# Retimed preamble of the gated mixture kernel (weight splitting, bias offsets, load order, norm shifts) and a separate schedule for the second chunk's routing work inside the first chunk

A Trainium2 kernel in raw Bass, reviewed for correctness before it was run.

## The reference

~~~python
import numpy as np
import jax
import jax.numpy as jnp
def _softmax(x, axis=-1):
    return jax.nn.softmax(x, axis=axis)
def _gelu(x):
    return jax.nn.gelu(x, approximate=True)
def _silu(x):
    return jax.nn.silu(x)
def _sigmoid(x):
    return jax.nn.sigmoid(x)
def _layernorm(x, axis=-1, eps=1e-05):
    m = jnp.mean(x, axis=axis, keepdims=True)
    v = jnp.var(x, axis=axis, keepdims=True)
    return (x - m) / jnp.sqrt(v + eps)
def _scatter_add(tgt, idx, src, axis=0):
    return tgt.at[idx].add(src)
def _segment_sum(src, seg, n):
    return jax.ops.segment_sum(src, seg, n)
kernel_name = 'mk_flamingo_gated_d1_seqx_r8_f64d92'
def setup_inputs(seed: int=0):
    np.random.seed(seed)
    _w = jnp.asarray
    def _rec_inputs():
        import jax
        import jax.numpy as jnp
        _rk = jax.random.key(seed)
        x = 7.22e-05 + 1 * jax.random.normal(jax.random.fold_in(_rk, 1), (32, 128, 128), jnp.float32)
        _lenS = 128 - jax.random.randint(jax.random.fold_in(_rk, 7), (32,), 0, max(1, 128 // 4) + 1, jnp.int32)
        _lenS2 = 128 - jax.random.randint(jax.random.fold_in(_rk, 8), (32,), 0, max(1, 128 // 4) + 1, jnp.int32)
        itok_S_0_31 = jax.random.randint(jax.random.fold_in(_rk, 11), (128,), 0, 32, jnp.int32)
        _ctx_1024P = jax.random.normal(jax.random.fold_in(_rk, 12), (32, 16, 128), jnp.float32)
        _ctx_1024c = jax.random.dirichlet(jax.random.fold_in(_rk, 512), 0.3 * jnp.ones((16,), jnp.float32), (32, 128))
        _ctx_1024t = jnp.einsum('bsk,bkd->bsd', _ctx_1024c, _ctx_1024P)
        _ctx_1024t = _ctx_1024t * jax.lax.rsqrt(jnp.mean(jnp.square(_ctx_1024t)) + 1e-12) * 0.953939
        ctx_1024 = 0.000121155 + 1.00018 * (_ctx_1024t + 0.3 * jax.random.normal(jax.random.fold_in(_rk, 612), (32, 128, 128), jnp.float32))
        _g = jax.random.normal(jax.random.fold_in(_rk, 9001), (2, 1), jnp.float32)
        _g = jnp.sign(_g) * jnp.maximum(jnp.abs(_g), 1.0) + (_g == 0) * 1.0
        g_xattn = _g[0]
        g_ffn = _g[1]
        return (x, itok_S_0_31, ctx_1024, g_xattn, g_ffn)
    x, itok_S_0_31, ctx_1024, g_xattn, g_ffn = _rec_inputs()
    def _L0_xattn_setup():
        import jax, jax.numpy as jnp
        import numpy as np
        NUM_LAYERS = 32
        IN_SIZE = 128
        OUT_SIZE = 128
        B, S = (32, 32)
        key = jax.random.key(seed)
        k1, k2, k3 = jax.random.split(key, 3)
        x = jax.random.normal(k1, (B, S, IN_SIZE), dtype=jnp.float32)
        layer_idx = jax.random.randint(k2, (S,), 0, NUM_LAYERS, dtype=jnp.int32)
        weight = jax.random.normal(k3, (NUM_LAYERS, OUT_SIZE, IN_SIZE), dtype=jnp.float32)
        return {'x': x, 'layer_idx': layer_idx, 'weight': weight}
    _L0_xattn_all = _L0_xattn_setup()
    _L0_xattn_in = {k: v for k, v in _L0_xattn_all.items() if k in ()}
    del _L0_xattn_all
    def _L0_ffn_setup():
        import jax, jax.numpy as jnp
        import numpy as np
        B, L, D = (2, 256, 128)
        E = 15
        H = D * 1
        K = 3
        T = 1.0
        key = jax.random.key(seed)
        ks = jax.random.split(key, 12)
        s = 0.02
        return {'x': jax.random.normal(ks[0], (B, L, D), dtype=jnp.float32), 'router_W': jax.random.normal(ks[1], (D, E), dtype=jnp.float32) * s, 'router_b': jnp.zeros((E,), dtype=jnp.float32), 'sW1': jax.random.normal(ks[2], (D, H), dtype=jnp.float32) * s, 'sb1': jnp.zeros((H,), dtype=jnp.float32), 'sW2': jax.random.normal(ks[3], (H, D), dtype=jnp.float32) * s, 'sb2': jnp.zeros((D,), dtype=jnp.float32), 'eW1': jax.random.normal(ks[4], (E, D, H), dtype=jnp.float32) * s, 'eb1': jnp.zeros((E, H), dtype=jnp.float32), 'eW2': jax.random.normal(ks[5], (E, H, D), dtype=jnp.float32) * s, 'eb2': jnp.zeros((E, D), dtype=jnp.float32)}
    _L0_ffn_all = _L0_ffn_setup()
    _L0_ffn_in = {k: v for k, v in _L0_ffn_all.items() if k in ('router_W', 'router_b', 'sW1', 'sb1', 'sW2', 'sb2', 'eW1', 'eb1', 'eW2', 'eb2')}
    del _L0_ffn_all
    return {'x': x, 'itok_S_0_31': itok_S_0_31, 'ctx_1024': ctx_1024, 'g_xattn': g_xattn, 'g_ffn': g_ffn, 'L0_ffn_router_W': _L0_ffn_in['router_W'], 'L0_ffn_router_b': _L0_ffn_in['router_b'], 'L0_ffn_sW1': _L0_ffn_in['sW1'], 'L0_ffn_sb1': _L0_ffn_in['sb1'], 'L0_ffn_sW2': _L0_ffn_in['sW2'], 'L0_ffn_sb2': _L0_ffn_in['sb2'], 'L0_ffn_eW1': _L0_ffn_in['eW1'], 'L0_ffn_eb1': _L0_ffn_in['eb1'], 'L0_ffn_eW2': _L0_ffn_in['eW2'], 'L0_ffn_eb2': _L0_ffn_in['eb2']}
def reference(x, itok_S_0_31, ctx_1024, g_xattn, g_ffn, L0_ffn_router_W, L0_ffn_router_b, L0_ffn_sW1, L0_ffn_sb1, L0_ffn_sW2, L0_ffn_sb2, L0_ffn_eW1, L0_ffn_eb1, L0_ffn_eW2, L0_ffn_eb2):
    import jax
    import jax.numpy as jnp
    def _L0_xattn_ref(x, layer_idx, weight):
        import jax, jax.numpy as jnp
        import numpy as np
        NUM_LAYERS = 32
        IN_SIZE = 128
        OUT_SIZE = 128
        B, S = (32, 32)
        w = weight[layer_idx]
        return jnp.einsum('bsd,sod->bso', x, w)
    def _L0_ffn_ref(x, router_W, router_b, sW1, sb1, sW2, sb2, eW1, eb1, eW2, eb2):
        import jax, jax.numpy as jnp
        import numpy as np
        B, L, D = (2, 256, 128)
        E = 15
        H = D * 1
        K = 3
        T = 1.0
        b, l, d = x.shape
        n = b * l
        xt = x.reshape(n, d)
        shared = jax.nn.relu(xt @ sW1 + sb1) @ sW2 + sb2
        logits = xt @ router_W + router_b
        probs = jax.nn.softmax(logits / T, axis=-1)
        top_p, top_i = jax.lax.top_k(probs, K)
        cw = jnp.zeros((n, E), dtype=probs.dtype)
        cw = cw.at[jnp.arange(n)[:, None], top_i].set(top_p)
        h = jax.nn.relu(jnp.einsum('nd,edh->neh', xt, eW1) + eb1)
        ye = jnp.einsum('neh,ehd->ned', h, eW2) + eb2
        routed = jnp.einsum('ned,ne->nd', ye, cw)
        return (shared + routed).reshape(b, l, d)
    x = x + jnp.tanh(g_xattn[0]) * _L0_xattn_ref(_layernorm(x, axis=-1), itok_S_0_31, ctx_1024)
    x = x + jnp.tanh(g_ffn[0]) * _L0_ffn_ref(_layernorm(x, axis=-1), L0_ffn_router_W, L0_ffn_router_b, L0_ffn_sW1, L0_ffn_sb1, L0_ffn_sW2, L0_ffn_sb2, L0_ffn_eW1, L0_ffn_eb1, L0_ffn_eW2, L0_ffn_eb2)
    return x
_drawn_inputs = setup_inputs
def setup_inputs(seed=0):
    import zlib
    import numpy as np
    out = dict(_drawn_inputs(seed))
    spreads = {'L0_ffn_router_b': (0.0, 0.8),
     'L0_ffn_sb1': (0.0, 0.8),
     'L0_ffn_sb2': (0.0, 0.661),
     'L0_ffn_eb1': (0.0, 0.8),
     'L0_ffn_eb2': (0.0, 0.8)}
    factors = {'L0_ffn_router_W': 8.0,
     'L0_ffn_sW1': 8.0,
     'L0_ffn_sW2': 8.0,
     'L0_ffn_eW1': 8.0,
     'L0_ffn_eW2': 8.0}
    for name, (base, spread) in spreads.items():
        noise = np.random.default_rng([zlib.crc32(name.encode()), seed]).standard_normal(out[name].shape)
        drawn = base * np.exp(spread * noise) if base else spread * noise
        out[name] = jnp.asarray(drawn.astype(out[name].dtype))
    for name, factor in factors.items():
        out[name] = (out[name] * factor).astype(out[name].dtype)
    return out
~~~

## The kernel before

This version passed the check below.

Parts that the change does not touch are left out, as marked.

~~~python
import numpy as np
import concourse.bass as bass
from concourse import mybir
from contextlib import ExitStack
F32 = mybir.dt.float32
F32R = mybir.dt.float32r
I32 = mybir.dt.int32
ALU = mybir.AluOpType
ACT = mybir.ActivationFunctionType
AX = mybir.AxisListType
EPS = 1e-5
TOPK = 3
def count(chunk, per, plus=0):
    k, r = chunk
    return k * (2 * per) + (r * per + plus)
def count_slot(chunk, per):
    k, r = chunk
    return k * per + ((r // 2 + 1) * per)
def held(eng, name, value):
    if isinstance(value, int):
        return value
    reg = eng.alloc_register(name)
    eng.reg_mov(reg, value)
    return reg
def before(chunk, n=1):
    return (chunk[0], chunk[1] - n)
def after(chunk):
    return (chunk[0], chunk[1] + 1)
def gated_moe_block(nc, x, itok, ctx_w, g_xattn, g_ffn, router_W, router_b, sW1, sb1, sW2, sb2,
                    eW1, eb1, eW2, eb2, out):
    NB, S, D = x.shape
    NMAT = ctx_w.shape[0]
    E = router_W.shape[1]
    NE = E + 1
    Q = 4
    TI = 4
    CS = Q * TI
    C = CS * NB
    NCHUNK = S // CS
    P = 128
    H = sW1.shape[1]
    assert D == P and H == P and NB == 32 and NCHUNK % 2 == 0
    NZ = 4
    NT = 8
    LAG = 5
    A_USUAL = dict(N1=0, T1=3, XT=3, CR=5, AX=6, S2=7, RS=9, NM=10, N2=10)
    B_USUAL = dict(T2=0, H2=0, LO=1, RT=2, SH=3, EX=3, CH=4, T3=7, CG=7)
    TY, YC, AY = 6, LAG - 1, 7
    def plan(c, last=NCHUNK):
        one, two = after(c), after(after(c))
        return [(one, B_USUAL)] * (last > 1) + [(two, A_USUAL)] * (last > 2)
    CTX_LOADS = 4
    CTX_PE, CTX_ACT, CTX_DVE = 6, 4, 2
    HALF = (NCHUNK - 2) * TI // 2
    CG = 4
    GROUP = [range(0, 2), range(2, 6), range(6, 10), range(10, 15)]
    PADK = TOPK + 5
    EW = E + 5
    DVE_LO = [1, 6, 10, 15]
    POOL_LO = [u for u in range(NE) if u not in DVE_LO]
    def lo_count(chunk, u, mine):
        return count(chunk, len(mine), len([v for v in mine if v <= u]))
    ctx = ExitStack()
    with ctx:
        def sb(name, shape, dt=F32):
            return ctx.enter_context(nc.sbuf_tensor(name, shape, dt))
        def ps(name, shape):
            return ctx.enter_context(nc.psum_tensor(name, shape, F32))
        def sem(name):
            return ctx.enter_context(nc.semaphore(name))
        scratch = nc.dram_tensor("gates_scratch", (NCHUNK, E, C), F32, kind="Internal").ap()
        ident = sb("ident", [P, P])
        ctxT = sb("ctxT", [P, NMAT, P])
        W1h, W1l = sb("W1h", [P, NE, H], F32R), sb("W1l", [P, NE, H], F32R)
        W2h, W2l = sb("W2h", [P, NE, D], F32R), sb("W2l", [P, NE, D], F32R)
        W2n = sb("W2n", [P, NE, D])
        rWs = sb("rWs", [P, 2, NE], F32R)
        rW = sb("rW", [P, NE])
# ... lines 79 to 81 left out
        b1rows, b2rows, offrows = sb("b1rows", [NE, H]), sb("b2rows", [NE, D]), sb("offrows", [NE, D])
        b1T, nb1T, offT = sb("b1T", [P, NE]), sb("nb1T", [P, NE]), sb("offT", [P, NE])
        NTILE = NCHUNK * TI
        xs = sb("xs", [P, NTILE, D])
# ... lines 86 to 90 left out
        x2l = [sb(f"x2l{p}", [P, C], F32R) for p in range(2)]
        stats1, mv1 = sb("stats1", [P, NTILE, 6]), sb("mv1", [P, NTILE, 2])
        veps1, rstd1, nmr1 = sb("veps1", [P, NTILE]), sb("rstd1", [P, NTILE]), sb("nmr1", [P, NTILE])
        stats2, mv2 = sb("stats2", [P, TI, 6]), sb("mv2", [P, TI, 2])
        veps2, rstd2, nmr2 = sb("veps2", [P, TI]), sb("rstd2", [P, TI]), sb("nmr2", [P, TI])
        mhalf = sb("mhalf", [P, NTILE])
        lg = sb("lg", [P, TI, E])
# ... lines 98 to 114 left out
        W1n = early[:, NMAT * P:NMAT * P + NE * H].rearrange("p (e h) -> p e h", e=NE)
        z = [ps(f"z{n}", [P, C]) for n in range(NZ)]
        y = ps("y", [P, C])
        tp = ps("tp", [P, C])
        att = ps("att", [P, C])
        misc = ps("misc", [P, C])
        s_idx, s_gate, s_bias, s_w1, s_w2, s_rw = (sem(n) for n in
            ("idx_loaded", "g_loaded", "bias_loaded", "W1_loaded", "W2_loaded", "router_loaded"))
        s_ctx = [sem(f"ctx_loaded{n}") for n in range(CTX_LOADS)]
        s_x = [sem("x_first_loaded"), sem("x_second_loaded"), sem("x_rest_loaded")]
        s_wg = [sem(f"gathered{p}") for p in range(2)]
        s_scr = sem("gates_written")
        s_cwb = [sem(f"gates_spread{g}") for g in range(CG)]
        s_out = [sem(f"out_stored{p}") for p in range(2)]
        s_ident, s_idv, s_idxok, s_rwpad, s_tg = (sem(n) for n in
            ("ident_made", "idx_step", "idx_ready", "router_padded", "tanh_ready"))
        s_ctp, s_ctA, s_ctD = sem("ctx_transposed"), sem("ctx_copied_scalar"), sem("ctx_copied_vector")
        s_b1T, s_b1c, s_off, s_offc, s_offT, s_offr = (sem(n) for n in
            ("b1_transposed", "b1_copied", "off_summed", "off_copied", "off_transposed", "off_ready"))
        s_whi, s_wlo, s_w2lo, s_wrest = (sem(n) for n in ("W_hi_made", "W1_lo_made", "W2_lo_made", "rW_split"))
# ... lines 135 to 150 left out
        LOOPS = (NCHUNK - 4) // 2
        TAIL = [(LOOPS, 1), (LOOPS, 2), (LOOPS, 3)]
        def load_x(eng, c0, c1, loaded, quarters=range(Q)):
            for q in quarters:
                rows = x.rearrange("b (c q i) d -> q b c (i d)", q=Q, i=TI)[q, :, c0:c1, :]
# ... lines 156 to 158 left out
        def _(sp):
            def matrices_of(c):
                k, r = c
                return nc.values_load_multi_w_load_instructions(
                    idx[0:1, bass.ds(k * (2 * CS) + r * CS, CS)], engines=(sp.engine,), min_val=0, max_val=NMAT - 1,
                    skip_runtime_bounds_check_because="brought into range on the chip")[1]
# ... lines 165 to 175 left out
            def write_gates(c):
                k, r = c
                sp.wait_ge(s_cwT, count(c, 1, 1))
                sp.dma_start(scratch[bass.ds(k * 2 + r, 1), :, :].rearrange("a e c -> (a e) c"),
                             cwT[r % 2][0:E, :]).then_inc(s_scr, 16)
            def spread_gates(c, groups=range(CG)):
                k, r = c
                if groups[0] == 0:
                    written = held(sp, f"written{r}", count(c, 16, 16))
                used = [held(sp, f"used{r}_{g}", count(before(c), NE, GROUP[g][-1] + 2)) if r >= 1 else 0
                        for g in groups]
                if r == 0:
# ... lines 188 to 196 left out
                    sp.dma_start(cwB[:, es[0]:es[-1] + 1, :].rearrange("p e c -> p (e c)"),
                                 src.partition_broadcast(P)).then_inc(s_cwb[g], 16)
            def store(c):
                k, r = c
                sp.wait_ge(s_fin, count(c, 1, 1))
                for q in range(Q):
                    rows = out[:, bass.ds(k * (2 * CS) + (r * CS + TI * q), TI), :]
                    sp.dma_start(rows.rearrange("b i d -> b (i d)"),
                                 ob[r % 2][32 * q:32 * q + 32, :, :].rearrange("p i d -> p (i d)"))\
                      .then_inc(s_out[r % 2], 16)
            load_x(sp, 0, 1, s_x[0], range(0, 2))
            per = NMAT // CTX_LOADS
            for n in range(CTX_LOADS):
                sp.dma_start(ctxn[:, n * per:(n + 1) * per, :],
                             ctx_w[n * per:(n + 1) * per].rearrange("m o d -> o m d")).then_inc(s_ctx[n], 16)
            sp.dma_start(b1rows[0:E, :], eb1).then_inc(s_bias, 16)
            sp.dma_start(b1rows[E:NE, :], sb1.rearrange("(a n) -> a n", a=1)).then_inc(s_bias, 16)
            sp.dma_start(b2rows[0:E, :], eb2).then_inc(s_bias, 16)
            sp.dma_start(b2rows[E:NE, :], sb2.rearrange("(a n) -> a n", a=1)).then_inc(s_bias, 16)
            sp.dma_start(rW[:, 0:E], router_W).then_inc(s_rw, 16)
            sp.dma_start(rb[:, :], router_b.partition_broadcast(P)).then_inc(s_rw, 16)
            sp.dma_start(W1n[:, 0, :], sW1).then_inc(s_w1, 16)
            sp.dma_start(W1n[:, 1:NE, :], eW1.rearrange("e d h -> d e h")).then_inc(s_w1, 16)
            load_x(sp, 1, 2, s_x[1])
            load_x(sp, 2, NCHUNK, s_x[2])
            sp.dma_start(W2n[:, 0, :], sW2).then_inc(s_w2, 16)
            sp.dma_start(W2n[:, 1:NE, :], eW2.rearrange("e h d -> h e d")).then_inc(s_w2, 16)
            sp.wait_ge(s_idxok, 1)
            gather((0, 1), matrices_of((0, 1)))
            at = matrices_of((0, 2))
            write_gates((0, 0))
            spread_gates((0, 0))
            gather((0, 2), at)
            def beside(c, left=NCHUNK):
                if left > 3:
                    at = matrices_of(after(after(after(c))))
                    gather(after(after(after(c))), at, range(0, CS // 2))
                if c[1] > 0:
                    store(before(c))
                if left > 1:
                    write_gates(after(c))
                    spread_gates(after(c), range(0, CG - 1))
                if left > 3:
                    gather(after(after(after(c))), at, range(CS // 2, CS))
                if left > 1:
                    spread_gates(after(c), range(CG - 1, CG))
            beside((0, 0))
            with sp.Fori(0, LOOPS) as k:
                for r in (1, 2):
                    beside((k, r))
            for n, c in enumerate(TAIL[:-1]):
                beside(c, len(TAIL) - n)
            store(before(TAIL[-1]))
            store(TAIL[-1])
            for p in range(2):
                sp.wait_ge(s_out[p], 16 * Q * (NCHUNK // 2))
        @block.gpsimd
        def _(pool):
            pool.memset(ident[:, :], 0.0).then_inc(s_ident, 1)
            pool.wait_ge(s_ident, 1)
            pool.affine_select(out=ident[:, :], in_=ident[:, :], compare_op=ALU.not_equal, fill=1.0,
                               base=0, pattern=[[-1, P]], channel_multiplier=1).then_inc(s_ident, 1)
            pool.memset(cw[:, :, E:NE], 1.0).then_inc(s_fill, 1)
            pool.memset(pr[:, :, E:EW], -1.0).then_inc(s_fill, 1)
            pool.memset(mhalf[:, :], -0.5).then_inc(s_mh, 1)
            pool.memset(xnT0[:, :, :, :], 0.0).then_inc(s_zero, 1)
            pool.wait_ge(s_mh, 1)
            def rsqrt(veps, rstd, ve, rsd, turn):
                pool.wait_ge(ve, turn)
                pool.tensor_tensor(rstd, veps, mhalf[:, 0:veps.shape[-1]], ALU.pow).then_inc(rsd, 1)
            rsqrt(veps1[:, 0:TI], rstd1[:, 0:TI], s_ve, s_rs1, 1)
            rsqrt(veps1[:, TI:2 * TI], rstd1[:, TI:2 * TI], s_ve, s_rs1, 2)
            rsqrt(veps2[:, :], rstd2[:, :], s_ve2, s_rs2, 1)
            rsqrt(veps1[:, 2 * TI:2 * TI + HALF], rstd1[:, 2 * TI:2 * TI + HALF], s_ve, s_rs1, 3)
            half = NE // 2
            for m in range(2):
                pool.wait_ge(s_whi, m + 3)
                sl = slice(m * half, (m + 1) * half)
                pool.tensor_tensor(W2l[:, sl, :], W2n[:, sl, :], W2h[:, sl, :].bitcast(F32),
                                   ALU.subtract).then_inc(s_w2lo, 1)
            rsqrt(veps2[:, :], rstd2[:, :], s_ve2, s_rs2, 2)
            rsqrt(veps1[:, 2 * TI + HALF:NTILE], rstd1[:, 2 * TI + HALF:NTILE], s_ve, s_rs1, 4)
            def experts(c, todo):
                for u in range(NE):
                    for f, at in todo:
                        if at.get("RS") == u:
                            rsqrt(veps2[:, :], rstd2[:, :], s_ve2, s_rs2, count(f, 1, 1))
                    if u not in POOL_LO:
                        continue
                    n = u % NT
                    pool.wait_ge(s_hi, count(c, NE, u + 1))
                    if c[1] > 0 or u >= NT:
                        pool.wait_ge(s_h2, count(c, NE, u + 1 - NT))
                    pool.tensor_tensor(tl[n][:, :], t[n], th[n][:, :].bitcast(F32),
                                       ALU.subtract).then_inc(s_loP, 1)
            experts((0, 0), plan((0, 0)))
            with pool.Fori(0, LOOPS) as k:
                for r in (1, 2):
                    experts((k, r), plan((k, r)))
            for n, c in enumerate(TAIL):
                experts(c, plan(c, len(TAIL) - n))
        @block.tensor
        def _(pe):
            def product(ps_out, wh, wl, xh, xl, start, stop, inc=None):
                nc.tensor.matmul(ps_out, wh, xh, start=start, stop=False)
                nc.tensor.matmul(ps_out, wh, xl, start=False, stop=False)
                return nc.tensor.matmul(ps_out, wl, xh, start=False, stop=stop)
            def transpose_xn(c):
                if c[1] > 1:
# ... lines 306 to 313 left out
            def cross(c):
                pe.wait_ge(s_e1, count(c, 1, 1))
                if c[1] % 2:
                    pe.wait_ge(s_wg[1], count_slot(c, 16 * CS))
                else:
                    pe.wait_ge(s_wg[0], count_slot(before(c, 2), 16 * CS))
                pe.wait_ge(s_x1, count(c, 1))
# ... lines 321 to 347 left out
            def router(c):
# ... lines 349 to 355 left out
                for i in range(TI):
                    sl = slice(i * P, (i + 1) * P)
                    nc.tensor.matmul(misc[:, i * 2 * NE:(i + 1) * 2 * NE], x2h[p][:, sl],
                                     rWs[:, :, :].rearrange("p h e -> p (h e)"), start=True, stop=False)
                    mm = nc.tensor.matmul(misc[:, i * 2 * NE:i * 2 * NE + NE], x2l[p][:, sl], rWs[:, 0, :],
                                          start=False, stop=True)
                mm.then_inc(s_lg, 1)
            def transpose_gates(c, more=True):
                pe.wait_ge(s_cw, count(c, 1, 1))
                bank = att if c[1] > 0 else tp
                if more and c[1] > 0:
                    pe.wait_ge(s_x1, count(c, 1, 2))
# ... lines 368 to 370 left out
            def first(c, u):
                p = c[1] % 2
                if u == 0:
                    pe.wait_ge(s_x2l, count(c, 1, 1))
                if c[1] == 0 and u == NZ - 1:
                    pe.wait_ge(s_offr, 1)
                if c[1] > 0 or u >= NZ:
                    pe.wait_ge(s_a, count(c, NE, u + 1 - NZ))
                product(z[u % NZ][:, :], W1h[:, u, :], W1l[:, u, :], x2h[p][:, :], x2l[p][:, :],
                        True, True).then_inc(s_z, 1)
            def second(c, u):
# ... lines 382 to 385 left out
                if u in POOL_LO:
                    pe.wait_ge(s_loP, lo_count(c, u, POOL_LO))
                else:
                    pe.wait_ge(s_loD, lo_count(c, u, DVE_LO))
                product(y[:, :], W2h[:, u, :], W2l[:, u, :], th[n][:, :], tl[n][:, :],
                        u == 0, False).then_inc(s_h2, 1)
            def finish_y(c):
# ... lines 393 to 400 left out
            def transpose_ctx(m):
                pe.wait_ge(s_ctx[m * CTX_LOADS * TI // NMAT], 16)
                if m >= NZ:
                    pe.wait_ge(s_ctD if m % 2 else s_ctA, (m - NZ) // 2 + 1)
                for i in range(TI):
                    mm = nc.tensor.transpose(z[m % NZ][:, i * P:(i + 1) * P], ctxn[:, m * TI + i, :], ident[:, :])
                mm.then_inc(s_ctp, 1)
            pe.wait_ge(s_ident, 2)
            for m in range(CTX_PE):
                transpose_ctx(m)
            transpose_xn((0, 0))
            for m in range(CTX_PE, NMAT // TI):
                transpose_ctx(m)
            pe.wait_ge(s_bias, 64)
            nc.tensor.transpose(misc[:, 0:NE], b1rows[:, :], ident[0:NE, 0:NE]).then_inc(s_b1T, 1)
            pe.wait_ge(s_idxok, 1)
            at = nc.values_load_multi_w_load_instructions(
                idx[0:1, 0:CS], engines=(pe.engine,), min_val=0, max_val=NMAT - 1,
                skip_runtime_bounds_check_because="brought into range on the chip")[1]
            cross_first()
            def offsets(es):
                for e in es:
                    mm = nc.tensor.matmul(z[NZ - 1][:, e:e + 1], W2n[:, (e + 1) % NE, :], b1T[:, e:e + 1],
                                          start=True, stop=True)
                return mm
            pe.wait_ge(s_w2, 32)
            pe.wait_ge(s_b1c, 2)
            transpose_xn((0, 1))
            offsets(range(0, NE // 2))
            transpose_xn2((0, 0))
            offsets(range(NE // 2, NE)).then_inc(s_off, 1)
            router((0, 0))
            pe.wait_ge(s_offc, 1)
            nc.tensor.transpose(z[NZ - 1][0:NE, 0:P], offT[:, :], ident[:, :]).then_inc(s_offT, 1)
            cross((0, 1))
            transpose_gates((0, 0))
            pe.wait_ge(s_wlo, 2)
            def experts(c, todo, left=NCHUNK):
                for u in range(NE):
                    first(c, u)
                    if u == LAG - 1 and c[1] == 0:
                        pe.wait_ge(s_w2lo, 2)
                    if u >= LAG:
                        second(c, u - LAG)
                    elif c[1] > 0:
                        second(before(c), NE + u - LAG)
                    if u == LAG - 1 and c[1] > 0:
                        finish_y(before(c))
                    for f, at in todo:
                        if at.get("T1") == u:
                            transpose_xn(f)
                        if at.get("CR") == u:
                            cross(f)
                        if at.get("T2") == u:
                            transpose_xn2(f)
                        if at.get("RT") == u:
                            router(f)
                        if at.get("T3") == u:
                            transpose_gates(f, left > 2)
                    if u == TY and c[1] > 0:
                        transpose_y(before(c), after(c) if left > 1 else c)
            experts((0, 0), plan((0, 0)))
            with pe.Fori(0, LOOPS) as k:
# ... lines 464 to 472 left out
        def _(act):
            act.dma_start(idx_raw[:, :], itok.rearrange("(a n) -> a n", a=1)).then_inc(s_idx, 16)
            load_x(act, 0, 1, s_x[0], range(2, Q))
            act.dma_start(gates_in[:, 0:1], g_xattn.partition_broadcast(P)).then_inc(s_gate, 16)
            act.dma_start(gates_in[:, 1:2], g_ffn.partition_broadcast(P)).then_inc(s_gate, 16)
            def norm(c, i0, dst, rstd, nmr, done, dyn):
                k, r = c
                for i in (i0, i0 + 1):
                    at = bass.ds(k * (2 * TI) + (r * TI + i), 1)
                    own = at if dyn else slice(i, i + 1)
                    last = nc.scalar.activation(dst[:, i, :], xs[:, at, :].rearrange("p a d -> p (a d)"),
                                                ACT.Identity, bias=nmr[:, own], scale=rstd[:, own])
                last.then_inc(done, 1)
            def norm1(c, i0):
                norm(c, i0, xn, rstd1, nmr1, s_xn, True)
            def norm2(c, i0):
                norm(c, i0, xn2, rstd2, nmr2, s_xn2, False)
            def copy_xnT(c):
                act.wait_ge(s_t1, count(c, 1, 1))
# ... lines 492 to 503 left out
            def copy_gates(c):
                act.wait_ge(s_t3, count(c, 1, 1))
                if c[1] > 1:
                    act.wait_ge(s_y, count(before(c), 1))
                    act.wait_ge(s_scr, count(before(c), 16))
                nc.scalar.activation(cwT[c[1] % 2][:, :], (att if c[1] > 0 else tp)[0:NE, :], ACT.Copy).then_inc(s_cwT, 1)
            def copy_y(c):
                act.wait_ge(s_y, count(c, 1, 1))
# ... lines 512 to 514 left out
            def experts(c, todo):
                for u in range(NE):
                    n = u % NT
                    for f, at in todo:
                        if at.get("N1") == u:
                            act.wait_ge(s_t1, count(f, 1))
                        if at.get("N2") == u:
                            act.wait_ge(s_nm2, count(f, 1, 1))
                            act.wait_ge(s_t2, count(f, 1))
                    act.wait_ge(s_a, count(c, NE, u + 1))
# ... lines 525 to 527 left out
                    for f, at in todo:
                        for half in range(2):
                            if at.get("N1") == u - half:
                                norm1(f, 2 * half)
                            if at.get("N2") == u - half:
                                norm2(f, 2 * half)
                        if at.get("XT") == u:
                            copy_xnT(f)
                        if at.get("H2") == u:
                            hi_x2(f)
                        if at.get("EX") == u:
                            exps(f)
                        if at.get("CG") == u:
                            copy_gates(f)
                    if u == YC and c[1] > 0:
                        copy_y(before(c))
            def copy_ctx(m):
                act.wait_ge(s_ctp, m + 1)
                nc.scalar.activation(ctxT[:, m * TI:(m + 1) * TI, :].rearrange("p m o -> p (m o)"), z[m % NZ][:, :],
                                     ACT.Copy).then_inc(s_ctA, 1)
            def hi_weights(raw, hi, loaded):
                half = NE // 2
                act.wait_ge(loaded, 32)
                for m in range(2):
                    sl = slice(m * half, (m + 1) * half)
                    nc.scalar.activation(hi[:, sl, :].rearrange("p e h -> p (e h)"),
                                         raw[:, sl, :].rearrange("p e h -> p (e h)"), ACT.Copy).then_inc(s_whi, 1)
            for m in range(0, CTX_ACT, 2):
                copy_ctx(m)
            act.wait_ge(s_nm1, 1)
            norm1((0, 0), 0)
            norm1((0, 0), 2)
            for m in range(CTX_ACT, NMAT // TI, 2):
                copy_ctx(m)
            act.wait_ge(s_t1, 1)
            act.wait_ge(s_zero, 1)
            for q in range(Q):
                own = slice(32 * q, 32 * q + 32)
                last = nc.scalar.activation(xnT0[:, :, q, own], tp[:, :].rearrange("p (i t) -> p i t", i=TI)[:, :, own],
                                            ACT.Copy)
            last.then_inc(s_e1, 1)
            act.wait_ge(s_gate, 32)
            nc.scalar.activation(tg[:, :], gates_in[:, :], ACT.Tanh).then_inc(s_tg, 1)
            hi_weights(W1n, W1h, s_w1)
            act.wait_ge(s_nm1, 2)
            act.wait_ge(s_t1, 1)
            norm1((0, 1), 0)
            norm1((0, 1), 2)
            copy_xnT((0, 1))
            act.wait_ge(s_nm2, 1)
            norm2((0, 0), 0)
            norm2((0, 0), 2)
            hi_x2((0, 0))
            hi_weights(W2n, W2h, s_w2)
            exps((0, 0))
            copy_gates((0, 0))
            act.wait_ge(s_nm2, 2)
            act.wait_ge(s_t2, 1)
            norm2((0, 1), 0)
            norm2((0, 1), 2)
            act.wait_ge(s_nm1, 3)
            experts((0, 0), plan((0, 0)))
            act.wait_ge(s_nm1, 4)
            with act.Fori(0, LOOPS) as k:
                for r in (1, 2):
                    experts((k, r), plan((k, r)))
            for n, c in enumerate(TAIL):
                experts(c, plan(c, len(TAIL) - n))
            copy_y(c)
        @block.vector
        def _(dve):
            def means(stats, mv, veps, first, n, bn, ag, ve, turn, filled=False):
                if filled:
                    dve.wait_ge(s_fill, 2)
                dve.wait_ge(bn, turn)
                for i in range(first, first + n):
                    last = nc.vector.bn_aggr(mv[:, i, :], stats[:, i, :])
                last.then_inc(ag, 1)
                dve.wait_ge(ag, turn)
                nc.vector.tensor_scalar_add(veps[:, first:first + n], mv[:, first:first + n, 1], EPS).then_inc(ve, 1)
            def shifts(mv, rstd, nmr, first, n, rsd, nm, turn):
                dve.wait_ge(rsd, turn)
                nc.vector.scalar_tensor_tensor(nmr[:, first:first + n], mv[:, first:first + n, 0], -1.0,
                                               rstd[:, first:first + n], ALU.mult, ALU.mult).then_inc(nm, 1)
            def stats1_of(first, n, turn):
                dve.wait_ge(s_x[min(turn, 3) - 1], 16 * Q)
                for i in range(first, first + n):
                    bn = nc.vector.bn_stats(stats1[:, i, :], xs[:, i, :])
                bn.then_inc(s_bn, 1)
            def x_of(c, i=0, n=TI):
                k, r = c
                return xs[:, bass.ds(k * (2 * TI) + (r * TI + i), n), :].rearrange("p i d -> p (i d)")
            def add_cross(c):
                dve.wait_ge(s_att, count(c, 1, 1))
# ... lines 622 to 625 left out
            def stats2_of(c, i0):
                for i in (i0, i0 + 1):
                    last = nc.vector.bn_stats(stats2[:, i, :], x_of(c, i, 1))
                last.then_inc(s_bn2, 1)
            def lo_x2(c):
                p = c[1] % 2
# ... lines 632 to 634 left out
            def over_experts(a):
                return a[:, :].unsqueeze(2).to_broadcast([P, TI, E])
            def shift_logits(c):
                dve.wait_ge(s_lg, count(c, 1, 1))
# ... lines 639 to 649 left out
            def choose(c):
# ... lines 651 to 658 left out
                for i in range(TI):
                    last = nc.vector.max(top[:, i, :], pr[:, i, 0:E])
                last.then_inc(s_top, 1)
                dve.wait_ge(s_top, count(c, 1, 1))
                nc.vector.memset(top[:, :, TOPK:8], -1.0).then_inc(s_low, 1)
                dve.wait_ge(s_fill, 2)
                dve.wait_ge(s_low, count(c, 1, 1))
                for i in range(TI):
                    last = nc.vector.match_replace(rest[:, i, :], top[:, i, :], pr[:, i, :], 0.0)
                last.then_inc(s_mr, 1)
                dve.wait_ge(s_mr, count(c, 1, 1))
                if c[1] > 0:
# ... lines 671 to 680 left out
            def scale(c, u):
# ... lines 682 to 692 left out
                if u == 0:
                    nc.vector.tensor_scalar(t[n], z[u % NZ][:, :], nb1T[:, 0:1], None, ALU.max).then_inc(s_a, 1)
                    return
                for g, es in enumerate(GROUP):
                    if es[0] == u - 1:
                        dve.wait_ge(s_cwb[g], count(c, 16, 16))
                nc.vector.scalar_tensor_tensor(t[n], z[u % NZ][:, :], nb1T[:, u:u + 1],
                                               cwB[:, u - 1, :], ALU.max, ALU.mult).then_inc(s_a, 1)
            def low(c, u):
# ... lines 702 to 707 left out
            def aggregate2(c, turn):
                dve.wait_ge(s_fill, 2)
                dve.wait_ge(s_bn2, turn)
                for i in range(TI):
                    last = nc.vector.bn_aggr(mv2[:, i, :], stats2[:, i, :])
                last.then_inc(s_ag2, 1)
                dve.wait_ge(s_ag2, count(c, 1, 1))
                nc.vector.tensor_scalar_add(veps2[:, :], mv2[:, :, 1], EPS).then_inc(s_ve2, 1)
            def experts(c, todo):
                turn = 0
                for u in range(NE):
# ... lines 719 to 726 left out
                    if u == 2 and c[1] == 0:
                        shifts(mv1, rstd1, nmr1, 2 * TI + HALF, HALF, s_rs1, s_nm1, 4)
                    for f, at in todo:
                        if at.get("AX") == u:
# ... lines 731 to 738 left out
                        if at.get("NM") == u:
                            shifts(mv2, rstd2, nmr2, 0, TI, s_rs2, s_nm2, count(f, 1, 1))
                        if at.get("LO") == u:
                            lo_x2(f)
                        if at.get("SH") == u:
                            shift_logits(f)
                        if at.get("CH") == u:
                            choose(f)
                    if u == AY and c[1] > 0:
# ... lines 748 to 755 left out
            nc.vector.tensor_scalar(idx[:, :], idx_raw[:, :], 0.0, float(NMAT - 1), ALU.max, ALU.min).then_inc(s_idxok, 1)
            def copy_ctx(m):
                dve.wait_ge(s_ctp, m + 1)
                nc.vector.tensor_copy(ctxT[:, m * TI:(m + 1) * TI, :].rearrange("p m o -> p (m o)"), z[m % NZ][:, :])\
                  .then_inc(s_ctD, 1)
            stats1_of(0, TI, 1)
            means(stats1, mv1, veps1, 0, TI, s_bn, s_ag, s_ve, 1)
            for m in range(1, CTX_DVE, 2):
                copy_ctx(m)
            shifts(mv1, rstd1, nmr1, 0, TI, s_rs1, s_nm1, 1)
            for m in range(CTX_DVE + 1, NMAT // TI, 2):
                copy_ctx(m)
            nc.vector.memset(rW[:, E:NE], 0.0).then_inc(s_rwpad, 1)
            dve.wait_ge(s_rwpad, 1)
            dve.wait_ge(s_rw, 32)
            nc.vector.tensor_copy(rWs[:, 0, :], rW[:, :]).then_inc(s_wrest, 1)
            dve.wait_ge(s_wrest, 1)
            nc.vector.tensor_tensor(rWs[:, 1, :], rW[:, :], rWs[:, 0, :].bitcast(F32), ALU.subtract).then_inc(s_wrest, 1)
            dve.wait_ge(s_b1T, 1)
            nc.vector.tensor_copy(b1T[:, :], misc[:, 0:NE]).then_inc(s_b1c, 1)
            nc.vector.tensor_scalar(nb1T[:, 0:1], misc[:, E:NE], -1.0, None, ALU.mult)
            nc.vector.tensor_scalar(nb1T[:, 1:NE], misc[:, 0:E], -1.0, None, ALU.mult).then_inc(s_b1c, 1)
            stats1_of(TI, TI, 2)
            means(stats1, mv1, veps1, TI, TI, s_bn, s_ag, s_ve, 2)
            half = NE // 2
            for m in range(2):
                dve.wait_ge(s_whi, m + 1)
                sl = slice(m * half, (m + 1) * half)
                nc.vector.tensor_tensor(W1l[:, sl, :], W1n[:, sl, :], W1h[:, sl, :].bitcast(F32),
                                        ALU.subtract).then_inc(s_wlo, 1)
            shifts(mv1, rstd1, nmr1, TI, TI, s_rs1, s_nm1, 2)
            dve.wait_ge(s_tg, 1)
            dve.wait_ge(s_xn, 2)
            add_cross((0, 0))
            dve.wait_ge(s_x1, 1)
            stats2_of((0, 0), 0)
            stats2_of((0, 0), 2)
            aggregate2((0, 0), 2)
            shifts(mv2, rstd2, nmr2, 0, TI, s_rs2, s_nm2, 1)
            stats1_of(2 * TI, HALF, 3)
            means(stats1, mv1, veps1, 2 * TI, HALF, s_bn, s_ag, s_ve, 3)
            lo_x2((0, 0))
            shifts(mv1, rstd1, nmr1, 2 * TI, HALF, s_rs1, s_nm1, 3)
            dve.wait_ge(s_fill, 2)
            dve.wait_ge(s_off, 1)
            nc.vector.tensor_copy(offT[:, :], z[NZ - 1][:, 0:NE]).then_inc(s_offc, 1)
            shift_logits((0, 0))
            dve.wait_ge(s_offT, 1)
            nc.vector.tensor_tensor(offrows[:, :], z[NZ - 1][0:NE, 0:P], b2rows[:, :], ALU.add).then_inc(s_offr, 1)
            choose((0, 0))
            add_cross((0, 1))
            dve.wait_ge(s_x1, 2)
            stats2_of((0, 1), 0)
            stats2_of((0, 1), 2)
            aggregate2((0, 1), 4)
            stats1_of(2 * TI + HALF, HALF, 4)
            shifts(mv2, rstd2, nmr2, 0, TI, s_rs2, s_nm2, 2)
            means(stats1, mv1, veps1, 2 * TI + HALF, HALF, s_bn, s_ag, s_ve, 4)
            experts((0, 0), plan((0, 0)))
            with dve.Fori(0, LOOPS) as k:
                for r in (1, 2):
                    experts((k, r), plan((k, r)))
            for n, c in enumerate(TAIL):
                experts(c, plan(c, len(TAIL) - n))
            add_y(c)
_INS = ['x', 'itok_S_0_31', 'ctx_1024', 'g_xattn', 'g_ffn', 'L0_ffn_router_W', 'L0_ffn_router_b', 'L0_ffn_sW1',
        'L0_ffn_sb1', 'L0_ffn_sW2', 'L0_ffn_sb2', 'L0_ffn_eW1', 'L0_ffn_eb1', 'L0_ffn_eW2', 'L0_ffn_eb2']
def kernel(**inputs):
    import numpy as _np
    import concourse.bacc as _bacc
    from concourse import mybir as _mybir
    from concourse.bass_utils import run_bass_kernel_spmd as _run
    nc = _bacc.Bacc("TRN2", target_bir_lowering=False, num_devices=1)
    arrays, args = {}, []
    for name in _INS:
        a = _np.ascontiguousarray(inputs[name])
        arrays[f"in_{name}"] = a
        args.append(nc.dram_tensor(f"in_{name}", a.shape, _mybir.dt.from_np(a.dtype), kind="ExternalInput").ap())
    x = arrays["in_x"]
    out = nc.dram_tensor("out_dram", x.shape, _mybir.dt.from_np(x.dtype), kind="ExternalOutput").ap()
    gated_moe_block(nc, *args, out)
    r = _run(nc, [arrays], core_ids=[0])
    return r.results[0]["out_dram"]
~~~

## The change

The change shortens the start-up before the first expert loop. W2 is loaded ahead of the bulk of `x`. Its high and low parts are made earlier, and the bias offsets become one run of matmuls issued as soon as W2 and `b1T` are ready. The W1 low parts and the layer-norm shifts of later chunks move away from the critical path on the vector engine. Inside chunk (0,0), a new table `B_FIRST` moves chunk (0,1)'s routing earlier on the scalar and vector engines and one to two experts later on the tensor engine, so its gates are ready sooner.

~~~diff
--- before.py
+++ after.py
@@ -44,12 +44,13 @@
     NT = 8
     LAG = 5
     A_USUAL = dict(N1=0, T1=3, XT=3, CR=5, AX=6, S2=7, RS=9, NM=10, N2=10)
     B_USUAL = dict(T2=0, H2=0, LO=1, RT=2, SH=3, EX=3, CH=4, T3=7, CG=7)
+    B_FIRST = dict(T2=2, H2=0, LO=0, RT=3, SH=0, EX=0, CH=1, T3=7, CG=7)
     TY, YC, AY = 6, LAG - 1, 7
     def plan(c, last=NCHUNK):
         one, two = after(c), after(after(c))
-        return [(one, B_USUAL)] * (last > 1) + [(two, A_USUAL)] * (last > 2)
+        return [(one, B_USUAL if c[1] > 0 else B_FIRST)] * (last > 1) + [(two, A_USUAL)] * (last > 2)
     CTX_LOADS = 4
     CTX_PE, CTX_ACT, CTX_DVE = 6, 4, 2
     HALF = (NCHUNK - 2) * TI // 2
     CG = 4
@@ -217,11 +218,11 @@
             sp.dma_start(rb[:, :], router_b.partition_broadcast(P)).then_inc(s_rw, 16)
             sp.dma_start(W1n[:, 0, :], sW1).then_inc(s_w1, 16)
             sp.dma_start(W1n[:, 1:NE, :], eW1.rearrange("e d h -> d e h")).then_inc(s_w1, 16)
             load_x(sp, 1, 2, s_x[1])
-            load_x(sp, 2, NCHUNK, s_x[2])
             sp.dma_start(W2n[:, 0, :], sW2).then_inc(s_w2, 16)
             sp.dma_start(W2n[:, 1:NE, :], eW2.rearrange("e h d -> h e d")).then_inc(s_w2, 16)
+            load_x(sp, 2, NCHUNK, s_x[2])
             sp.wait_ge(s_idxok, 1)
             gather((0, 1), matrices_of((0, 1)))
             at = matrices_of((0, 2))
             write_gates((0, 0))
@@ -265,16 +266,17 @@
                 pool.wait_ge(ve, turn)
                 pool.tensor_tensor(rstd, veps, mhalf[:, 0:veps.shape[-1]], ALU.pow).then_inc(rsd, 1)
             rsqrt(veps1[:, 0:TI], rstd1[:, 0:TI], s_ve, s_rs1, 1)
             rsqrt(veps1[:, TI:2 * TI], rstd1[:, TI:2 * TI], s_ve, s_rs1, 2)
-            rsqrt(veps2[:, :], rstd2[:, :], s_ve2, s_rs2, 1)
-            rsqrt(veps1[:, 2 * TI:2 * TI + HALF], rstd1[:, 2 * TI:2 * TI + HALF], s_ve, s_rs1, 3)
-            half = NE // 2
-            for m in range(2):
+            def lo_w2(m):
+                sl = slice(m * NE // 2, (m + 1) * NE // 2)
                 pool.wait_ge(s_whi, m + 3)
-                sl = slice(m * half, (m + 1) * half)
                 pool.tensor_tensor(W2l[:, sl, :], W2n[:, sl, :], W2h[:, sl, :].bitcast(F32),
                                    ALU.subtract).then_inc(s_w2lo, 1)
+            lo_w2(0)
+            rsqrt(veps2[:, :], rstd2[:, :], s_ve2, s_rs2, 1)
+            lo_w2(1)
+            rsqrt(veps1[:, 2 * TI:2 * TI + HALF], rstd1[:, 2 * TI:2 * TI + HALF], s_ve, s_rs1, 3)
             rsqrt(veps2[:, :], rstd2[:, :], s_ve2, s_rs2, 2)
             rsqrt(veps1[:, 2 * TI + HALF:NTILE], rstd1[:, 2 * TI + HALF:NTILE], s_ve, s_rs1, 4)
             def experts(c, todo):
                 for u in range(NE):
@@ -424,12 +426,11 @@
                                           start=True, stop=True)
                 return mm
             pe.wait_ge(s_w2, 32)
             pe.wait_ge(s_b1c, 2)
+            offsets(range(NE)).then_inc(s_off, 1)
             transpose_xn((0, 1))
-            offsets(range(0, NE // 2))
             transpose_xn2((0, 0))
-            offsets(range(NE // 2, NE)).then_inc(s_off, 1)
             router((0, 0))
             pe.wait_ge(s_offc, 1)
             nc.tensor.transpose(z[NZ - 1][0:NE, 0:P], offT[:, :], ident[:, :]).then_inc(s_offT, 1)
             cross((0, 1))
@@ -568,8 +569,9 @@
             last.then_inc(s_e1, 1)
             act.wait_ge(s_gate, 32)
             nc.scalar.activation(tg[:, :], gates_in[:, :], ACT.Tanh).then_inc(s_tg, 1)
             hi_weights(W1n, W1h, s_w1)
+            hi_weights(W2n, W2h, s_w2)
             act.wait_ge(s_nm1, 2)
             act.wait_ge(s_t1, 1)
             norm1((0, 1), 0)
             norm1((0, 1), 2)
@@ -577,9 +579,8 @@
             act.wait_ge(s_nm2, 1)
             norm2((0, 0), 0)
             norm2((0, 0), 2)
             hi_x2((0, 0))
-            hi_weights(W2n, W2h, s_w2)
             exps((0, 0))
             copy_gates((0, 0))
             act.wait_ge(s_nm2, 2)
             act.wait_ge(s_t2, 1)
@@ -776,14 +777,14 @@
             nc.vector.tensor_scalar(nb1T[:, 0:1], misc[:, E:NE], -1.0, None, ALU.mult)
             nc.vector.tensor_scalar(nb1T[:, 1:NE], misc[:, 0:E], -1.0, None, ALU.mult).then_inc(s_b1c, 1)
             stats1_of(TI, TI, 2)
             means(stats1, mv1, veps1, TI, TI, s_bn, s_ag, s_ve, 2)
-            half = NE // 2
-            for m in range(2):
+            def lo_w1(m):
                 dve.wait_ge(s_whi, m + 1)
-                sl = slice(m * half, (m + 1) * half)
+                sl = slice(m * NE // 2, (m + 1) * NE // 2)
                 nc.vector.tensor_tensor(W1l[:, sl, :], W1n[:, sl, :], W1h[:, sl, :].bitcast(F32),
                                         ALU.subtract).then_inc(s_wlo, 1)
+            lo_w1(0)
             shifts(mv1, rstd1, nmr1, TI, TI, s_rs1, s_nm1, 2)
             dve.wait_ge(s_tg, 1)
             dve.wait_ge(s_xn, 2)
             add_cross((0, 0))
@@ -791,15 +792,15 @@
             stats2_of((0, 0), 0)
             stats2_of((0, 0), 2)
             aggregate2((0, 0), 2)
             shifts(mv2, rstd2, nmr2, 0, TI, s_rs2, s_nm2, 1)
+            dve.wait_ge(s_off, 1)
+            nc.vector.tensor_copy(offT[:, :], z[NZ - 1][:, 0:NE]).then_inc(s_offc, 1)
+            lo_w1(1)
             stats1_of(2 * TI, HALF, 3)
             means(stats1, mv1, veps1, 2 * TI, HALF, s_bn, s_ag, s_ve, 3)
             lo_x2((0, 0))
-            shifts(mv1, rstd1, nmr1, 2 * TI, HALF, s_rs1, s_nm1, 3)
             dve.wait_ge(s_fill, 2)
-            dve.wait_ge(s_off, 1)
-            nc.vector.tensor_copy(offT[:, :], z[NZ - 1][:, 0:NE]).then_inc(s_offc, 1)
             shift_logits((0, 0))
             dve.wait_ge(s_offT, 1)
             nc.vector.tensor_tensor(offrows[:, :], z[NZ - 1][0:NE, 0:P], b2rows[:, :], ALU.add).then_inc(s_offr, 1)
             choose((0, 0))
@@ -807,10 +808,11 @@
             dve.wait_ge(s_x1, 2)
             stats2_of((0, 1), 0)
             stats2_of((0, 1), 2)
             aggregate2((0, 1), 4)
+            shifts(mv1, rstd1, nmr1, 2 * TI, HALF, s_rs1, s_nm1, 3)
+            shifts(mv2, rstd2, nmr2, 0, TI, s_rs2, s_nm2, 2)
             stats1_of(2 * TI + HALF, HALF, 4)
-            shifts(mv2, rstd2, nmr2, 0, TI, s_rs2, s_nm2, 2)
             means(stats1, mv1, veps1, 2 * TI + HALF, HALF, s_bn, s_ag, s_ve, 4)
             experts((0, 0), plan((0, 0)))
             with dve.Fori(0, LOOPS) as k:
                 for r in (1, 2):
~~~

## The check

The check is the build for the chip, then a run in the instruction-level simulator with its race detector on. The run must end, and the outputs must be finite and agree with the reference within bounds. The ways it can end:

A. it passes
B. a data race: two accesses to the same memory (SBUF, PSUM or DRAM) that nothing orders, a PSUM bank conflict among them
C. a semaphore race: a wait that different increments can meet, or an increment or clear that is not ordered with a wait and can change what the wait sees
D. deadlock or hang: instructions wait on each other for ever, whether the build finds the cycle, the simulator stops, or the run times out
E. NaN or inf turns up in an output or on the way
F. wrong values: finite, but they differ from the reference by more than the check allows
G. a read of memory that was never written or still holds another tile's data, or an access out of bounds
H. the build refuses the kernel: no space, an operand or instruction that the hardware rules do not allow, or a check of the builder such as low-precision accumulation
I. the chip stops the program with an error

## The review, before the run

The constants are NCHUNK=8, CS=16, TI=4, NE=16, NZ=4, HALF=12 and LOOPS=2. Only chunk (0,0) has `c[1] == 0`, so `B_FIRST` applies once, to f=(0,1).

**Deadlock in `B_FIRST` (the place trusted least).**
- ACT at u=0 runs `hi_x2(f)` and then `exps(f)`. DVE at u=0 runs `lo_x2(f)` and `shift_logits(f)`. These wait on PE work at u=2 (`transpose_xn2`) and u=3 (`router`).
- PE must therefore reach u=3 with at most `scale(c,0)` from DVE. In `first`, `if c[1] > 0 or u >= NZ` skips the `s_a` wait for u=0..3. u=3 needs only `s_offr`, which DVE raises in the preamble. `second` starts at u=5.
- DVE runs `scale(0)`, ACT makes its high part, PE T2 at u=2 feeds `hi_x2`, then `lo_x2`, then `router` at u=3, then `shift_logits`, `exps`, and `choose` at DVE u=1.
- At PE u=3 the todo order puts `router((0,1))` before `transpose_xn((0,2))`. That transpose needs `norm1((0,2),2)` at ACT u=1, after `s_a` reaches 2. DVE reaches `scale(1)` once `shift_logits` is done, so no cycle forms.
- Within one u the code order is LO, SH, CH on DVE and H2, EX on ACT, which suits equal numbers.

**Bank `tp`.** T2 of (0,1) still precedes T1 of (0,2). The router between them consumes `x2l`, so the low-part work has finished. `copy_gates((0,0))` read `tp` before ACT wrote `xn2` for (0,1).

**Bank `z[3]`.**
- `copy_ctx(7)` precedes the DVE increments of `s_b1c`, and PE waits `s_b1c, 2` before `offsets(range(NE))`.
- DVE copies after `s_off`. PE transposes after `s_offc`. DVE reads after `s_offT`. `first(…,3)` waits for `s_offr`.
- All sixteen columns are standalone `start=True, stop=True`, so clearing written-bits loses no partial sum.

**`s_whi`.** ACT still raises 1, 2 for W1 and 3, 4 for W2. `lo_w1` waits for 1 and 2; `lo_w2` waits for 3 and 4. The slices evaluate to 0:8 and 8:16. PE still waits `s_wlo, 2` and `s_w2lo, 2`.

**Pool order.** The sequence is `lo_w2(0)`, `rsqrt(veps2)` turn 1, `lo_w2(1)`, `veps1` turn 3, `veps2` turn 2, `veps1` turn 4. The chunk-0 second norm now depends on W2's high part. ACT makes that before `wait_ge(s_nm1, 2)` from only `s_w2`, so no loop closes.

**DVE order.**
- `s_ve` is raised in order 1 to 4, and `s_rs1` and `s_nm1` follow in order.
- The third `shifts` now follows `aggregate2((0,1), 4)`. Pool's third rsqrt needs only `s_ve` at 3 and the two W2 steps. ACT's `wait_ge(s_nm1, 3)` still precedes `experts((0,0))`, and the fourth shift stays at u=2.
- The early `wait_ge(s_off, 1)` depends on `cross_first`, W2 and `b1T`, all independent of later DVE work.

**`rstd2` and `nmr2` reuse.** The second rsqrt needs `s_ve2` at 2. That comes after `choose((0,0))`, hence after `exps((0,0))`, hence after `norm2((0,0))` read them.

**`W1n` inside `early`.** `lo_w1(1)` now reads it later. Any later occupant filled by `spread_gates((0,0))` is ordered by `choose((0,0))`, PE's gate transpose, `copy_gates` and `s_cwT`. `lo_w1(1)` precedes `choose((0,0))` on in-order DVE. The exact aliasing is in omitted lines, which leaves a small risk of a race.

**Load order.** `s_w2` still totals 32 and `s_x[2]` still 64, each waited in full. No reader relies on DMA queue order.

**Misc bank and routing buffers.** `shift_logits((0,0))` precedes `lo_x2((0,1))` on DVE, so the router's `x2l` dependency protects `misc`. `choose((0,0))` precedes `shift_logits((0,1))`, protecting the softmax buffers.

**Numerics.** Operands, shapes and dtypes are unchanged.

Chances: A 88%, B 4%, C 1%, D 4%, E 0.5%, F 1%, G 0.5%, H 0.5%, I 0.5%.

Forecast: A

## The result

The version passed the check.

## An earlier try

An earlier version of this change deadlocked:

~~~text
DeadlockException: Deadlock detected!
simulate(): machine quiescent with 18 timeline(s) still parked — deadlock:
  core 0 I-1077: parked on SemWait { wait: SyncWait { sync_type: semaphore, id: 178, ant_name: Some("t_hi"), wait_mode: sem_ge_imm, wait_value: Some(8), wait_reg: None }, receive_overhead_ns: 35 }
  core 0 I-1079: parked on DeviceAcquire { device: Engine { engine: Pool, component: WAIT_STAGE }, role: OTHER, parts: DeviceParts { mask: 65535, mode: 0 } }
  core 0 I-1695: parked on DeviceAcquire { device: Engine { engine: PE, component: WAIT_STAGE }, role: OTHER, parts: DeviceParts { mask: 65535, mode: 0 } }
  core 0 I-1695: parked on SemWait { wait: SyncWait { sync_type: semaphore, id: 158, ant_name: Some("x1_ready"), wait_mode: sem_ge_imm, wait_value: Some(3), wait_reg: None }, receive_overhead_ns: 29 }
  core 0 I-1696: parked on DeviceAcquire { device: Engine { engine: PE, component: WAIT_STAGE }, role: OTHER, parts: DeviceParts { mask: 65535, mode: 0 } }
  core 0 I-1697: parked on DeviceAcquire { device: Engine { engine: PE, component: WAIT_STAGE }, role: OTHER, parts: DeviceParts { mask: 65535, mode: 0 } }
[cut]
~~~

From that version to this one:

~~~diff
--- before.py
+++ after.py
@@ -39,19 +39,19 @@
     NCHUNK = S // CS
     P = 128
     H = sW1.shape[1]
     assert D == P and H == P and NB == 32 and NCHUNK % 2 == 0
     NZ = 4
     NT = 8
     LAG = 5
     A_USUAL = dict(N1=0, T1=3, XT=3, CR=5, AX=6, S2=7, RS=9, NM=10, N2=10)
     B_USUAL = dict(T2=0, H2=0, LO=1, RT=2, SH=3, EX=3, CH=4, T3=7, CG=7)
-    B_FIRST = dict(T2=2, H2=0, LO=0, RT=3, SH=0, EX=0, CH=1, T3=5, CG=5)
+    B_FIRST = dict(T2=2, H2=0, LO=0, RT=3, SH=0, EX=0, CH=1, T3=7, CG=7)
     TY, YC, AY = 6, LAG - 1, 7
     def plan(c, last=NCHUNK):
         one, two = after(c), after(after(c))
         return [(one, B_USUAL if c[1] > 0 else B_FIRST)] * (last > 1) + [(two, A_USUAL)] * (last > 2)
     CTX_LOADS = 4
     CTX_PE, CTX_ACT, CTX_DVE = 6, 4, 2
     HALF = (NCHUNK - 2) * TI // 2
     CG = 4
     GROUP = [range(0, 2), range(2, 6), range(6, 10), range(10, 15)]
~~~

## Which parts matter

Each of these was run through the same check:

- the change without its part at lines 269 to 431 (from `rsqrt(veps2[:, :], rstd2[:, :], s_ve2, s_rs2, 1)`) of the kernel before: passed the check
- the change without its part at lines 780 to 795 (from `half = NE // 2`) of the kernel before: deadlocked ("DeadlockException: Deadlock detected! / simulate(): machine quiescent with 20 timeline(s) still parked — deadlock: /   core 0 I-1063: parked on SemWait { wait: SyncWait { sync_type: semaphore, id: 151, ant_name: Some("ln2_var_eps"), wait_mode: sem_ge_imm, wait_value: Some(2), wait_reg: None }, receive_overhead_ns: 35 }")
- the change without its part at lines 798 to 812 (from `shifts(mv1, rstd1, nmr1, 2 * TI, HALF, s_rs1, s_nm1, 3)`) of the kernel before: failed with a data race ("PsumBankConflict: PSUM bank conflict (core 0): DVE READ(z3) and the earlier PE WRITE(z3) both use PSUM bank 3, partitions 0-31, and nothing orders them: the earlier instruction is PE instruction #86 and engine DVE is only synchronized with PE instructions through #77. Two engines may not access one 2048-byte PSUM bank within the same 32-partition quadrant at the same time, reads included and whether or not their bytes overlap (here partitions 0-15 on PE and 0-127 on DVE): the bank is one single-ported RAM per partition and the hardware does not arbitrate")

## Why

**The gate transpose of chunk (0,1).** The earlier try decides this place. It differs from the passing version only in `T3=5` and `CG=5` instead of 7.

- `transpose_gates((0,1))` writes bank `att` and executes `pe.wait_ge(s_x1, count(c, 1, 2))`, which is 0·2 + 1·1 + 2 = 3. The preamble gives the first two increments, through `add_cross((0, 0))` and `add_cross((0, 1))`. The third is `add_cross((0,2))`, placed by `AX=6` in DVE's u=6. It starts with `dve.wait_ge(s_att, count(c, 1, 1))`, so it needs `cross((0,2))`, which `CR=5` places in PE's u=5.
- With `T3=5` both pieces of PE work fall in u=5. The loop is `for f, at in todo:` and `plan` lists `one` before `two`. In code order the waiter, `transpose_gates((0,1))`, comes first, and `cross((0,2))`, which the third increment needs, comes after it on the same engine. PE waits for its own later work. The log shows this: I-1695 is parked on `x1_ready` with `wait_value: Some(3)`.
- The Pool wait on `t_hi` for 8 fits as a consequence. With `CG=5` ACT would stop in `copy_gates`, and u=7 is Pool's next expert after u=5, because 6 is in `DVE_LO`. ACT's high-part lines are left out, so this is inference.
- With `T3=7`, PE issues `cross((0,2))` in u=5 and `first(c, 6)` in u=6, so DVE can reach `AX=6`. `T3=6` was not run.

**The bias-offset chain in `z[3]`.** Three steps pass the bank between engines.

- DVE copies `offT` after `dve.wait_ge(s_off, 1)`.
- PE transposes after `pe.wait_ge(s_offc, 1)`.
- DVE reads again after `dve.wait_ge(s_offT, 1)`.

The change moves the copy earlier. The insertion and the deletion lie in different parts, so each part-run holds half of the move.

- Without the part at 780 to 795 the copy is gone, and nothing raises `s_offc`. PE stops before the transpose and DVE stops later at `s_offT`. `aggregate2((0, 1), 4)` is then never reached, which fits the parked wait for 2 on `ln2_var_eps`.
- Without the part at 798 to 812 there are two copies. The first raises `s_offc` and releases the transpose. No wait before the second orders it after the transpose, since `s_off` is already satisfied, so it reads `z3` while PE may write it. The tool reports that pair, with partitions 0-15 on PE and 0-127 on DVE.

**The early routing.** `first` skips the `s_a` wait for u=0 to 3 in chunk (0,0). PE can therefore reach T2 in u=2 and the router in u=3 while `scale(c,0)` is the only `scale` that DVE has done. DVE's `SH=0` and ACT's `EX=0` then find their producers. A table with the router at u=4 or later would need `s_a` of at least 1 to get there. That variant was not run.

**Pool order and the joined offsets.** The change without its part at 269 to 431 also passed. Neither the new Pool order nor the single `offsets(range(NE))` run is needed for correctness. `s_whi` still counts W1 as 1 and 2 and W2 as 3 and 4, so the waits `m + 1` and `m + 3` keep their meaning.

**Not settled.** `B_FIRST`, the load order and the earlier `hi_weights(W2n, W2h, s_w2)` were not run separately. What shares `early` with `W1n` is in omitted lines. The evidence shown that `lo_w1(1)` reads it safely is the passing run and the passing run without the part at 269 to 431, both with the race detector on.

## On a chip

The pass does not show that the new order is faster on a chip. The Trainium skill's "SBUF — State Buffer" page says that a VectorE instruction with two SBUF inputs and a GpSimd instruction that reads SBUF contend for an exclusive port, and the code now places `lo_w2` on Pool near `lo_w1` on DVE. No chip run is shown.

## The review in hindsight

The forecast was right. The step that carried it was the cycle hunt in `B_FIRST`: `if c[1] > 0 or u >= NZ` lets PE reach T2 and the router with `scale(c,0)` the only `scale` done on DVE. The `z[3]` chain of `s_off`, `s_offc` and `s_offT` was also traced correctly, and both failing part-runs concern that chain.

There is one real gap. The deadlock section ends with the early routing and `transpose_xn((0,2))`, and never traces `T3` and `CG`. The printed `transpose_gates` has `pe.wait_ge(s_x1, count(c, 1, 2))`, which is 3 here, and this is the wait on which the earlier try stuck. Placing `CR=5`, `AX=6` and `T3=7` side by side would have closed it. The values equal those of `B_USUAL`, which the kernel before used in this chunk, and the version passed, so the omission did no harm, but the no-cycle conclusion was not complete without it.

## What to carry to other kernels

When a schedule table moves work between slots, take each wait inside the moved routine, compute its value, and find the slot and engine of the increment that meets it. If that increment depends on later work of the waiting engine, the schedule deadlocks; inside one slot, the order of the work list decides. When an instruction that hands a PSUM bank to another engine is moved, check that it is issued exactly once: here, with none the waiter stopped for ever, and with two nothing ordered the second access.
